# A change to a kernel

A Trainium2 kernel in raw Bass. Each change is traced through the code before it is run; then its result is given, and at the end why.

## The inputs

The reference program's inputs, by name, type and shape:

~~~text
x: float32 [6250, 256]
src: int32 [200000]
dst: int32 [200000]
L0_gnn_W: float32 [256, 256]
L0_gnn_att_src: float32 [4, 64]
L0_gnn_att_dst: float32 [4, 64]
L0_gnn_bias: float32 [256]
L0_mix_w_qkv: float32 [256, 768]
L0_mix_b_qkv: float32 [768]
L0_mix_kln_g: float32 [32]
L0_mix_kln_b: float32 [32]
L0_mix_vln_g: float32 [32]
L0_mix_vln_b: float32 [32]
L0_mix_w1: float32 [256, 256]
L0_mix_b1: float32 [256]
L0_mix_w2: float32 [256, 256]
L0_mix_b2: float32 [256]
L0_ffn_gamma: float32 [256]
L0_ffn_beta: float32 [256]
L0_ffn_Wr: float32 [256, 8]
L0_ffn_br: float32 [8]
L0_ffn_W1: float32 [8, 256, 512]
L0_ffn_b1: float32 [8, 512]
L0_ffn_W2: float32 [8, 512, 256]
L0_ffn_b2: float32 [8, 256]
~~~

## The kernel

This version passes the check below. Parts that the changes do not touch are left out, as marked.

~~~python
import math
from contextlib import ExitStack, contextmanager
import concourse.bass as bass
from concourse import mybir
P = 128
F32 = mybir.dt.float32
I32 = mybir.dt.int32
I16 = mybir.dt.int16
BF16 = mybir.dt.bfloat16
U32 = mybir.dt.uint32
ALU = mybir.AluOpType
ACT = mybir.ActivationFunctionType
# ... lines 13 to 18 left out
CHUNK = 7
# ... lines 20 to 23 left out
GE = EG * P
# ... lines 25 to 35 left out
SPARE_F = 8
PADDED = 1 << 14
COUNTED = 27
PART = 4
REACH, MORE = 21 / 128, 51 / 32
# ... lines 41 to 46 stand in the diff
    E = src.shape[0]
    NT = -(-N // P)
    TAIL = N - (NT - 1) * P
    FULL = NT - 1
# ... lines 51 to 57 left out
    HW_ = D + 2 * HEADS
# ... lines 59 to 62 left out
    NE, _, H = W1.shape
# ... lines 64 to 67 left out
    REGION = (NT + 4) * P
    NBLK = -(-((2 * N + NE * (P - 1)) // P) // 2) * 2
    SPARE = NBLK - -(-2 * N // P)
    assert NBLK <= P and NBLK >= 6
    sent_dram = nc.dram_tensor("sent_dram", (NE * REGION + max(SPARE, SPARE_F) * P, D), F32).ap()
    done_dram = nc.dram_tensor("done_dram", (NBLK * P, D), F32).ap()
    x1_dram = nc.dram_tensor("x1_dram", (NT * P, D), F32).ap()
    zero_dram = nc.dram_tensor("zero_dram", (P, D), F32).ap()
    block_table = nc.dram_tensor("block_table", (2, P), I32).ap()
    node_table = nc.dram_tensor("node_table", (NT * P, HW_), F32).ap()
    edge_src = nc.dram_tensor("edge_src", ((NSB + 1) * SB,), I32).ap()
    edge_dst_1 = nc.dram_tensor("edge_dst", ((NSB + 1) * SB + 1,), I32).ap()
    edge_dst = edge_dst_1[0:(NSB + 1) * SB]
    local_dram = nc.dram_tensor("local_dram", (GT * P, GE), BF16).ap()
    factor_dram = nc.dram_tensor("factor_dram", (NT * P + P, 3, 2 * HEADS), BF16).ap()
    xT_dram = xT
    base_dram = nc.dram_tensor("base_dram", (NT * P, D), F32).ap()
    mixed_dram = nc.dram_tensor("mixed_dram", (NT * P, D), F32).ap()
    SETS = tuple(zip((FULL,) + tuple(c - 1 for c in CUTS), CUTS + (0,)))
    spans = tuple(zip((0,) + tuple(x + 1 for x in CLOSED[:-1]), CLOSED))
# ... lines 88 to 98 left out
    mix_at, route_at, table_at, final_at = {}, {}, [], {}
    for t in range(FULL, -1, -1):
        mix_at[t] = mix_first + FULL - t
    for t in range(FULL, -1, -1):
# ... lines 103 to 105 left out
        if t < FULL:
            at = max(at, route_at[t + 1] + 1)
        if t + 3 <= FULL:
            at = max(at, route_at[t + 3] + (4 if t + 3 >= CUTS[0] else 5))
        if any(t == hi for hi, _ in SETS[1:]):
            at = max(at, table_at[-1] - 4, mix_at[0] - 3)
        route_at[t] = at
        if any(t == lo for _, lo in SETS):
            table_at.append(at + 6)
            if len(table_at) == 1:
                firsts_at = table_at[0] + 2
# ... lines 117 to 119 left out
    for z, (_, lo) in enumerate(SETS):
        first = spans[span_of[z]][0]
        routed = 2 * sum(P if t < FULL else TAIL for t in range(lo, SETS[first][0] + 1))
# ... lines 123 to 127 left out
    BLOCKS_MAX = max(set_blocks)
    GONE = -(-BLOCKS_MAX * NE // HW_)
# ... lines 130 to 138 stand in the diff
        mix_number[t] = len(job_step)
        job_at[mix_at[t]] = (len(job_step), "mix", t, 0)
        job_step[len(job_step)] = mix_at[t]
    for z in range(len(SETS)):
        at = max(table_at[z] + (7 if z else 4), max(job_at) + (1 if z else 4))
# ... lines 144 to 148 left out
    for n, kind, _, _ in job_at.values():
        same = [m for m, other, _, _ in job_at.values() if m <= n and m % 2 == n % 2]
        kinds = {m: other for m, other, _, _ in job_at.values()}
        xe_count[n] = sum(1 for m in same if kinds[m] == "block")
    tiles_in = [range(hi, lo - 1, -1) for hi, lo in SETS]
# ... lines 154 to 163 left out
    for w, (_, z) in enumerate(spans):
        for c, a in enumerate(range(SETS[z][1], SETS[spans[w][0]][0] + 1, P // NE)):
            reloc_at[table_at[z] + 6 + 2 * c] = (z, a, min(P // NE, SETS[spans[w][0]][0] + 1 - a))
# ... lines 167 to 172 left out
    for s in range(STEPS):
        if s + 1 in job_at and job_at[s + 1][1] == "block":
            turn_number[("job", job_at[s + 1][0])] = len(turn_number)
        for t in range(FULL, -1, -1):
            if route_at[t] + 3 == s:
                turn_number[("tile", t)] = len(turn_number)
        for half, after in (("low", 6), ("high", 7)):
            for t in SORTED:
                if route_at[t] + after == s:
# ... lines 182 to 189 left out
    for c in range(len(pieces)):
        extra_at[firsts_at + 3 + c] = ("piece", c)
# ... lines 192 to 196 left out
    with ExitStack() as ctx:
        def sem(name):
            return ctx.enter_context(nc.semaphore(name))
        def sb(name, shape, dt=F32, c=ctx):
            return c.enter_context(nc.sbuf_tensor(name, shape, dt))
# ... lines 202 to 215 left out
        general = sb("general", [1, 1], I32)
        share = sb("share", [P, NT, 2])
        places = sb("places", [P, NT, 2], I32)
# ... lines 219 to 231 left out
        src_all = sb("src_all", [P, NG, EG], I32, c=edge_life)
# ... lines 233 to 235 left out
        first_tile = sb("first_tile", [1, NG], I32, c=edge_life)
        first_node = sb("first_node", [1, NG], I32, c=edge_life)
        second_tile = sb("second_tile", [1, NG], I32, c=edge_life)
        W1_f = sb("W1_f", [P, NE, KT, H], c=edge_life)
        W2_f = sb("W2_f", [P, NE, HK, D], c=edge_life)
        in_W1 = lambda lo, n: W1_f[:].rearrange("p e k n -> p (e k n)")[:, lo:lo + n]
        in_W2 = lambda lo, n: W2_f[:].rearrange("p e k n -> p (e k n)")[:, lo:lo + n]
# ... lines 243 to 273 left out
        LOADS = [
# ... lines 275 to 376 left out
        def node_rows(i, rows):
            return bass.ds(i * P, rows)
# ... lines 379 to 401 left out
        with phase() as (ph, sem):
# ... lines 403 to 476 left out
            PIECES = [(c * CHUNK, (c + 1) * CHUNK) for c in range(CHUNKS - 1)] + [((CHUNKS - 1) * CHUNK, NT - 3), (NT - 3, NT)]
            SPREADS = [(0, 2), (2, CHUNK)] + [(c * CHUNK, (c + 1) * CHUNK) for c in range(1, CHUNKS)]
            spread_of = lambda t: next(n for n, (lo, hi) in enumerate(SPREADS) if lo <= t < hi)
            piece = lambda n: slice(*PIECES[n])
            raw_at = {15: 0, 17: 1, 26: 2, 30: 3, 36: 4, 42: 5}
            rows_weighed = {20: (0, 1), 31: (2, 3), 37: (4,), 43: (5,), 47: (6,)}
            with nc.Block() as block:
                @block.sync
                def _(sp):
                    def load_x(c):
                        lo, hi = c * CHUNK, min((c + 1) * CHUNK, FULL)
                        if c == 0:
                            sp.dma_start(acc[:, 0:2, 0:D], x[0:2 * P].rearrange("(t p) n -> p t n", p=P)).then_inc(x_first, 16)
                            lo = 2
                        sp.dma_start(acc[:, lo:hi, 0:D], x[lo * P:hi * P].rearrange("(t p) n -> p t n", p=P)).then_inc(x_in[c], 16)
# ... lines 492 to 494 left out
                    def keep_rows(n):
                        lo, hi = PIECES[n]
                        sp.wait_ge(exps_ready, 2 * (n + 1))
                        sp.dma_start(node_table[lo * P:hi * P].rearrange("(t p) n -> p t n", p=P),
                                     acc[:, lo:hi, 0:HW_]).then_inc(table_out, 16)
# ... lines 500 to 502 left out
                    for a, b, k in group_rows:
                        lo, hi = (k * P + a) * GE, (k * P + b) * GE
                        sp.dma_start(dst_g[a:b, k], dst[lo:hi].rearrange("(p e) -> p e", e=GE)).then_inc(dst_in, 16)
# ... lines 506 to 523 left out
                def _(pool):
# ... lines 525 to 538 left out
                def _(act):
                    def root(c):
                        lo, hi = SPREADS[c]
                        act.wait_ge(mv_ready, hi)
                        act.activation(std_x[:, lo:hi], mv_x[:, lo:hi, 1], ACT.Sqrt, bias=eps_col[:]).then_inc(std_ready, 1)
# ... lines 544 to 552 left out
                    def exponentials(n):
                        act.wait_ge(raw_kept, n + 1)
                        act.activation(acc[:, piece(n), D:D + HEADS], raw[:, piece(n), 0:HEADS], ACT.Exp).then_inc(exps_ready, 1)
                        act.activation(acc[:, piece(n), D + HEADS:HW_], raw[:, piece(n), 0:HEADS], ACT.Exp, scale=SLOPE).then_inc(exps_ready, 1)
# ... lines 557 to 563 left out
                    for t in range(NT):
                        if t < len(LOADS):
                            to, frm = LOADS[t]
                            act.dma_start(to, frm).then_inc(loads_done, 16)
# ... lines 568 to 581 left out
                def _(pe):
# ... lines 583 to 664 left out
                def _(dve):
# ... lines 666 to 675 left out
                    def inverse_deviations(c):
                        lo, hi = SPREADS[c]
                        dve.wait_ge(std_ready, c + 1)
                        dve.reciprocal(rstd_x[:, lo:hi], std_x[:, lo:hi]).then_inc(rstd_ready, 1)
# ... lines 680 to 700 left out
                    def keep_raw(n):
                        dve.wait_ge(h_copied, PIECES[n][1])
                        dve.tensor_copy(raw[:, piece(n)], acc[:, piece(n), D:HW_]).then_inc(raw_kept, 1)
# ... lines 704 to 790 left out
                    def weight_means(n):
                        cols, total, _ = kv_parts[n]
                        dve.wait_ge(qkv_centred, 2 * KT)
                        dve.tensor_reduce(total, cols, AX_X, ALU.add).then_inc(w_summed, 1)
                    def weights_centred(n):
                        cols, total, to = kv_parts[n]
                        dve.wait_ge(w_summed, n + 1)
                        for side in range(2):
                            dve.scalar_tensor_tensor(out=to[:, side * D:(side + 1) * D].rearrange("p (h c) -> p h c", h=MH),
# ... lines 800 to 925 left out
                    dve.tensor_reduce(max_part[:, 1], source_scores(piece(len(PIECES) - 1)), AX_X, ALU.max).then_inc(partial_ready, 1)
                    dve.tensor_reduce(min_part[:, 1], source_scores(piece(len(PIECES) - 1)), AX_X, ALU.min).then_inc(partial_ready, 1)
# ... lines 928 to 951 left out
        _, loop_sem = last_phase.enter_context(phase())
        loop_marks = []
        def loop_stage(ph):
            def sem(name):
                loop_marks.append(loop_sem("loop_" + name))
                return loop_marks[-1]
# ... lines 958 to 999 left out
            end_i = sb("end_i", [P, 2, NE], I32, c=ph)
            begin = sb("begin_f", [P, NE + 1], c=ph)
# ... lines 1002 to 1008 stand in the diff
            bias_parts = cells(0, (H + D) // 2).bitcast(BF16)
            bias_of = cells((H + D) // 2, NE * P // 2).bitcast(BF16).rearrange("p (e n) -> p e n", e=NE)
# ... lines 1011 to 1017 left out
            piece_first = cells(spot_ids_at + WIDEST * NT // 2, len(pieces)).bitcast(I32)[0:1]
# ... lines 1019 to 1053 left out
            sorted_home = (w2_s, weff)
            pick_home = [home.rearrange("p (h n) -> p h n", h=2) for home in (beff[:], y_tile0)]
            sort_at = 5840
            counts_s, kinds, hit_s, spots, incl, off, filled = (cells(sort_at + a, n) for a, n in (
# ... lines 1058 to 1075 left out
            gone = cells((FULL + 1 - GONE - SETS[0][1]) * HW_, BLOCKS_MAX * NE)[0:1].rearrange("p (k e) -> p k e", e=NE)
# ... lines 1077 to 1108 left out
            far_parts = [(lo, min(lo + 15, NT - NEAR)) for lo in range(0, NT - NEAR, 15)]
            den_ready, gat_ready, x1_ready, mv_ready, std_ready, xd_ready = (sem("r_" + n) for n in (
                "den_ready", "gat_ready", "x1_ready", "mv_ready", "std_ready", "xd_ready"))
            logits_done, logit_ready, gap_ready, both_ready, counted, place_ready, seen_ready, place_i_ready = (sem("r_" + n) for n in (
# ... lines 1113 to 1120 stand in the diff
            y_ready = sem("y_ready")
            dve_chain, consts_ready, after_ready, weights_f, weights_2 = (sem("f_" + n) for n in (
                "dve_chain", "consts_ready", "after_ready", "weights", "weights_2"))
# ... lines 1124 to 1127 left out
            def small_writes(s):
                return (sum(1 for n, kind, _, _ in job_at.values() if job_step[n] + (2 if kind == "mix" else 3) < s), sum(1 for t in route_at if route_at[t] + 3 < s),
                        sum(1 for t in route_at if route_at[t] + 4 < s), sum(1 for at in table_at[:1] if at - 1 < s))
            def jobs_with(s):
                return job_at[s] if s in job_at else None
            def set_of(t):
                return next(x for x, (hi, lo) in enumerate(SETS) if lo <= t <= hi)
# ... lines 1135 to 1137 left out
                return 16 * NE * sum(1 for z in CLOSED if z <= x)
            def moved_by(x):
                return sum(1 for z, _, _ in reloc_at.values() if z <= x)
# ... lines 1141 to 1147 stand in the diff
                return tile_rows(2 * e)
            def stored(u, n):
                return 16 * len(range(u, n + 1, 2))
            def on_sync(sp):
# ... lines 1152 to 1156 left out
                def node_window(s):
                    g, w = NG - 1 - s, s % WINDOWS
                    first = sp.value_load(first_node[0:1, g:g + 1], min_val=0, max_val=N)
                    if s >= WINDOWS:
                        sp.wait_ge(picked, s - WINDOWS + 1)
                    sp.dma_start(window[:, w], factor_dram[bass.ds(first, P)]).then_inc(window_in[w], 16)
# ... lines 1163 to 1195 left out
                def block_inputs(n, x, k):
                    b, u = first_block[x] + k, n % 2
                    sp.wait_ge(table_ready, 3 * (x + 1))
                    at = sp.value_load(blk_row[0:1, b:b + 1], min_val=0, max_val=NE * REGION // P + SPARE_F - 1)
                    if k == 0:
                        sp.wait_ge(ys_ready, NT)
# ... lines 1202 to 1209 stand in the diff
                        sp.wait_ge(x1_first, 16 * FIRST_KEPT)
                        sp.wait_ge(x1_out, 16 * (NT - FIRST_KEPT - SETS[0][1]))
                    if ("job", n - 2) in turn_number:
                        sp.wait_ge(x_turned, turn_number[("job", n - 2)] + 1)
                    sp.dma_start(xe[:, u], sent_dram[bass.ds(at * P, P)]).then_inc(xe_in[u], 16)
# ... lines 1215 to 1232 left out
                        x1_first if t > FULL - FIRST_KEPT else x1_out if t >= SETS[0][1] else x1_second, 16)
                def keep_sorted(t):
# ... lines 1235 to 1257 stand in the diff
                        if t < 6:
                            sp.wait_ge(ones_there, 1)
# ... lines 1260 to 1263 left out
                                     node_table[rows, 0:D].rearrange("p (h c) -> p h c", h=HEADS)).then_inc(nodes_in[u], 16)
                        sp.dma_start(node_rows_in[:, u, AW:AW + 2 * HEADS], node_table[rows, D:HW_]).then_inc(nodes_in[u], 16)
# ... lines 1266 to 1273 stand in the diff
                def x1_again(t):
                    f, rows = final_number[t], tile_rows(t)
# ... lines 1276 to 1285 left out
                with sp.If(general_value(sp) == 0):
# ... lines 1287 to 1293 left out
                    for s in range(STEPS + LAG):
# ... lines 1295 to 1302 left out
                            sp.dma_start(zero_dram, hid[:, 0:D]).then_inc(zero_out, 16)
                        for b in range(SPARE_F):
# ... lines 1305 to 1311 stand in the diff
                        for i in range(NT):
                            if i // 2 - 2 == c:
# ... lines 1314 to 1332 left out
                        for t in range(FULL, -1, -1):
                            if route_at[t] - 1 == c:
                                mixed_again(t)
# ... lines 1336 to 1342 stand in the diff
                        if c == 16:
                            split_biases()
                        if c == table_at[0]:
                            bias_rows()
                        for k in range(PAIRS):
# ... lines 1348 to 1357 stand in the diff
                            if sum_at[t] + 1 == c:
                                give(t)
                    for v in range(TAIL_SPOTS):
                        sp.wait_ge(y_out[v], 16 * sum(1 for f in range(len(final_at)) if spot_of(f) == v))
            def on_gpsimd(pool):
# ... lines 1363 to 1374 left out
                def scatter(t):
# ... lines 1376 to 1378 left out
                    for c in range(2):
                        pool.indirect_dma_start(out=sent_dram, out_offset=bass.IndirectOffsetOnAxis(ap=places[0:rows, t, c:c + 1], axis=0),
# ... lines 1381 to 1394 left out
                with pool.If(general_value(pool) == 0):
                    for s in range(STEPS + RING):
                        if s < NS:
                            gather(s)
                        for t in range(FULL, SETS[0][1] - 1, -1):
                            if route_at[t] + 7 == s:
# ... lines 1401 to 1404 left out
            def on_vector(dve):
# ... lines 1406 to 1411 left out
                def piece_at(c):
                    piece_nodes[c] = dve.value_load(piece_first[:, c:c + 1], min_val=0, max_val=P - width[pieces[c][0]])
                def keep_extra(s):
# ... lines 1415 to 1421 left out
                    if kind == "piece":
                        w = width[pieces[n][0]]
                        at = counts_of[:, bass.ds(piece_nodes.pop(n), w)]
# ... lines 1425 to 1444 left out
                def first_nodes():
                    firsts = code_rows[0:1].rearrange("p g (h j) -> p (g h) j", h=PARTS)[:, :, 0]
                    for w in widths:
                        at = [c for c, (g, _) in enumerate(pieces) if width[g] == w]
# ... lines 1449 to 1452 left out
                def edge_codes():
# ... lines 1454 to 1456 left out
                    node, high, low = code_work[0], code_work[1].bitcast(I32), code_work[2].bitcast(I32)
# ... lines 1458 to 1529 left out
                def tiles(s):
                    g = NG - 1 - s
                    tiles_of[s] = (dve.value_load(first_tile[0:1, g:g + 1], min_val=0, max_val=NT - 1),
                                   dve.value_load(second_tile[0:1, g:g + 1], min_val=0, max_val=NT))
                def add_up(s):
# ... lines 1535 to 1539 left out
                    for here, part in ((t, in_first), (t2, in_second)):
                        at = acc[:, bass.ds(here, 1), 0:AW]
# ... lines 1542 to 1583 left out
                def denominators(t):
                    i, rows = route_number(t), tile_rows(t)
                    dve.wait_ge(added, 2 * min(route_at[t], NS))
# ... lines 1587 to 1646 left out
                def sort_out(t):
                    i, n = route_number(t), sort_number(t)
                    u = i % 2
                    dve.tensor_copy(counts_s, both_counts).then_inc(place_ready, 1)
                    dve.wait_ge(place_ready, i + 1)
                    dve.tensor_tensor(kinds[:, 0], counts_s[:, 0], filled, ALU.add)
# ... lines 1653 to 1664 stand in the diff
                    pick_s = pick_home[n % 2]
                    if n == 0:
# ... lines 1667 to 1671 left out
                    then(dve.tensor_tensor(filled, filled, counts_s[:, 1], ALU.add))
                    for h in range(2):
                        dve.scalar_tensor_tensor(out=pick_s[:, h], in0=ids_here, scalar=spots[:, 1, 1 + h:2 + h], in1=pick_s[:, h],
                                                 op0=ALU.is_equal, op1=ALU.add).then_inc(pick_s_ready, 1)
                    dve.tensor_scalar(places[:, t], spots[:, :, 0], 1.0, None, ALU.mult).then_inc(place_i_ready, 1)
                def table(x):
# ... lines 1678 to 1682 left out
                    if x:
                        then(dve.tensor_tensor(pos[:], filled, region[:], ALU.subtract))
# ... lines 1685 to 1693 left out
                    then(dve.tensor_scalar(jump[:], jump[:], float(REGION // P), None, ALU.add))
                    numbers = ids_here[0:1, 0:nb]
                    then(dve.tensor_tensor(gone[:, 0:nb], numbers.unsqueeze(2).broadcast_to([1, nb, NE]),
                                           blk_end[0:1].unsqueeze(1).broadcast_to([1, nb, NE]), ALU.is_ge))
                    then(dve.tensor_reduce(blk_f[:, 0, 0:nb], gone[:, 0:nb], AX_X, ALU.add))
                    dve.tensor_scalar(blk_expert[:, b0:b0 + nb], blk_f[:, 0, 0:nb], float(NE - 1), None, ALU.min).then_inc(table_ready, 1)
                    then(dve.tensor_tensor(gone[:, 0:nb], gone[:, 0:nb], jump[0:1].unsqueeze(1).broadcast_to([1, nb, NE]), ALU.mult))
                    then(dve.tensor_reduce(blk_f[:, 1, 0:nb], gone[:, 0:nb], AX_X, ALU.add))
# ... lines 1702 to 1705 left out
                    if x in CLOSED:
                        then(dve.scalar_tensor_tensor(out=filled, in0=end_f[:], scalar=float(P), in1=region[:], op0=ALU.mult, op1=ALU.add))
# ... lines 1708 to 1711 left out
                    if x == 0:
                        then(dve.tensor_tensor(filled, pos[:], region[:], ALU.add))
# ... lines 1714 to 1724 left out
                def relocate(x, a, tiles, at):
# ... lines 1726 to 1728 left out
                    dve.wait_ge(xd_ready, sum(1 for t in route_at if route_at[t] + 2 <= at))
# ... lines 1730 to 1741 left out
                def shares(x):
                    hi, lo = SETS[x]
                    cols = slice(lo, hi + 1)
# ... lines 1745 to 1764 left out
                tile_of = {f: t for t, f in final_number.items()}
# ... lines 1766 to 1806 left out
                with dve.If(general_value(dve) == 0):
# ... lines 1808 to 1821 left out
                    then(dve.tensor_scalar(region[:], iota8[:], float(REGION), None, ALU.mult))
# ... lines 1823 to 1825 left out
                    for s in range(STEPS):
# ... lines 1827 to 1833 left out
                        if s in extra_at and extra_at[s][0] == "piece":
# ... lines 1835 to 1855 left out
                        if s == table_at[0] + 2:
# ... lines 1857 to 1862 left out
                        for t in range(FULL, -1, -1):
                            if route_at[t] + 4 == s:
                                choose(t)
                            if route_at[t] + 5 == s and t >= SETS[0][1]:
                                locate(t)
                            if route_at[t] + 5 == s and t in SORTED:
                                sort_out(t)
                        for x in range(len(SETS)):
                            if table_at[x] == s:
# ... lines 1872 to 1876 left out
                        for t in range(FULL, -1, -1):
                            if route_at[t] + 2 == s:
                                normed(t)
                            if route_at[t] + 1 == s:
                                first_sum(t)
                            if route_at[t] == s:
# ... lines 1883 to 1892 left out
                        if s + 1 in extra_at and extra_at[s + 1][0] == "piece":
# ... lines 1894 to 1899 left out
                        for x in range(len(SETS)):
                            if table_at[x] + 2 == s:
# ... lines 1902 to 1907 left out
            def on_scalar(act):
# ... lines 1909 to 1948 left out
                def take_tile(t):
                    i, rows = route_number(t), tile_rows(t)
                    act.wait_ge(x_turned, turn_number[("tile", t)] + 1)
                    if i >= 1:
# ... lines 1953 to 1970 stand in the diff
                    if n == 0:
                        act.wait_ge(down_done, NT)
                    if n >= 2:
                        act.wait_ge(sorted_out, 16 * (n - 1))
                    act.activation(sorted_home[n % 2][:, 0 if half == "low" else 1], ps_xT[:, KT * P:2 * KT * P], ACT.Copy).then_inc(xT_taken, 1)
                def exponentials(x):
                    hi, lo = SETS[x]
                    act.wait_ge(x1_first, 16 * FIRST_KEPT)
                    act.wait_ge(gap_ready, route_number(lo) + 1)
                    act.activation(ex[:, lo:hi + 1], gaps[:, lo:hi + 1], ACT.Exp).then_inc(ex_ready, 1)
# ... lines 1981 to 2022 left out
                with act.If(general_value(act) == 0):
# ... lines 2024 to 2028 left out
                    for lo, hi in far_parts:
                        act.dma_start(factor_rows[:, lo:hi], factor_parts[:, lo:hi]).then_inc(far_out, 16)
                    node_picks(1)
                    for s in range(STEPS):
                        for t in range(FULL, -1, -1):
                            if route_at[t] + 2 == s:
                                root(t)
                            if route_at[t] + 1 == s:
# ... lines 2037 to 2039 left out
                        if s + 1 in extra_at and extra_at[s + 1][0] == "piece":
# ... lines 2041 to 2062 left out
                        for t in range(FULL, -1, -1):
                            if route_at[t] + 3 == s:
                                take_tile(t)
                        for t in SORTED:
                            if route_at[t] + 6 == s:
                                take_sorted("low", t)
# ... lines 2069 to 2077 stand in the diff
                            if table_at[x] == s:
                                exponentials(x)
            def on_tensor(pe):
# ... lines 2081 to 2111 left out
                def expert_of(n, kind, a, k):
                    b = first_block[a] + k
                    pe.wait_ge(table_ready, 3 * (a + 1))
                    experts[n] = pe.value_load(blk_expert[0:1, b:b + 1], min_val=0, max_val=NE - 1)
                def up(n, kind, a, k):
# ... lines 2117 to 2124 left out
                    if kind == "block":
# ... lines 2126 to 2133 left out
                        pe.matmul(ps_up[:, :], bias_of[0:BR, bass.ds(e, 1)].rearrange("p o n -> p (o n)"), bias_parts[0:BR, 0:H], start=True, stop=False)
                        pe.wait_ge(xT_taken, turn_number[("job", n)] + 1)
                        for c in range(KT):
                            last = pe.matmul(ps_up[:, :], xnT[:, u, c], W1_f[:, bass.ds(e, 1), c], start=False, stop=(c == KT - 1))
# ... lines 2138 to 2156 left out
                def down(n, kind, a, k):
# ... lines 2158 to 2163 left out
                    if kind == "block":
# ... lines 2165 to 2167 left out
                        pe.matmul(ps_small[:, down_at], bias_of[0:BR, bass.ds(e, 1)].rearrange("p o n -> p (o n)"), bias_parts[0:BR, H:], start=True, stop=False)
                        for c in range(HK):
                            last = pe.matmul(ps_small[:, down_at], turned_rows(n, kind)[:, c], W2_f[:, bass.ds(e, 1), c], start=False, stop=(c == HK - 1))
# ... lines 2171 to 2185 left out
                def count(t):
                    i, rows = route_number(t), tile_rows(t)
                    pe.wait_ge(both_ready, i + 1)
                    if t in SORTED:
# ... lines 2190 to 2196 left out
                def sort(half, t):
                    n = sort_number(t)
                    pe.wait_ge(pick_s_ready, 2 * (n + 1))
# ... lines 2200 to 2213 left out
                def extra(kind, n):
                    number = sum(1 for at in extra_at if at < (pair_at[n] if kind == "pair" else spread_at[n] if kind == "spread"
                                                              else firsts_at + 3 + n if kind == "piece" else firsts_at))
# ... lines 2217 to 2221 left out
                    if kind == "piece":
# ... lines 2223 to 2239 left out
                with pe.If(general_value(pe) == 0):
# ... lines 2241 to 2243 left out
                    for s in range(STEPS):
# ... lines 2245 to 2262 left out
                        for t in range(FULL, -1, -1):
                            if route_at[t] + 3 == s:
                                turn_tile(t)
                        for t in SORTED:
                            if route_at[t] + 6 == s:
                                sort("low", t)
                        for t in SORTED:
                            if route_at[t] + 7 == s:
# ... lines 2271 to 2294 left out
                        for t in range(FULL, -1, -1):
                            if route_at[t] + 3 == s:
                                logits(t)
                            if route_at[t] + 4 == s:
                                count(t)
                        if table_at[0] - 1 == s:
# ... lines 2301 to 2305 left out
        def sem(name):
            return next(idle_marks)
# ... lines 2308 to 2310 left out
        def key_values_stage(ph):
            pad_row = sb("pad_row", [1, 2, PAD + 1], I32, c=ph)
# ... lines 2313 to 2510 left out
        def edges_stage(ph):
# ... lines 2512 to 2539 left out
            def on_sync(sp):
# ... lines 2541 to 2543 left out
                with sp.Fori(0, NSB) as b:
                    sp.wait_ge(g["max_free"], b + 1)
                    sp.dma_start(src_idx[:].unsqueeze(1), src_v[bass.ds(b, 1)].rearrange("b p j -> p b j")).then_inc(g["idx_in"], 16)
                    sp.dma_start(dst_row[:], edge_dst[bass.ds(b * SB, SB)].partition_broadcast(P)).then_inc(g["row_in"], 16)
                with sp.Fori(0, NSB) as b:
                    sp.wait_ge(g["max_free"], NSB + 1)
                    sp.wait_ge(g["sum_free"], b + 1)
                    sp.dma_start(src_idx[:].unsqueeze(1), src_v[bass.ds(b, 1)].rearrange("b p j -> p b j")).then_inc(g["idx_in"], 16)
                    sp.dma_start(dst_col[:].unsqueeze(1), dst_v[bass.ds(b, 1)].rearrange("b p j -> p b j")).then_inc(g["col_in"], 16)
                    sp.dma_start(dst_row[:], edge_dst[bass.ds(b * SB, SB)].partition_broadcast(P)).then_inc(g["row_in"], 16)
# ... lines 2554 to 2593 left out
            def on_vector(dve):
                def largest(b, t):
                    n = b * NT + t
                    dve.tensor_scalar(pick_n[:].rearrange("p (j e) -> p j e", j=GB), dst_row[:].rearrange("p (e j) -> p j e", j=GB),
                                      node_ids[:, bass.ds(t, 1)], None, ALU.is_equal).then_inc(g["max_pick"], 1)
# ... lines 2599 to 2609 left out
                def add_edges(b, t):
                    n = b * NT + t
                    dve.tensor_scalar(pick_n[:], dst_row[:], node_ids[:, bass.ds(t, 1)], None, ALU.is_equal).then_inc(g["pick_n_ready"], 1)
# ... lines 2613 to 2678 left out
        def routing_stage(ph):
            after = sb("after", [P, P], c=ph)
# ... lines 2681 to 2726 left out
            def on_sync(sp):
# ... lines 2728 to 2739 left out
                for b in range(SPARE):
                    sp.dma_start(sent_dram[NE * REGION + b * P:NE * REGION + (b + 1) * P], zero_rows[:]).then_inc(empty_out, 16)
# ... lines 2742 to 2750 left out
            def on_vector(dve):
# ... lines 2752 to 2893 left out
                dve.tensor_scalar(region[:], iota8[:], float(REGION), None, ALU.mult).then_inc(f_set, 1)
# ... lines 2895 to 2931 left out
            def on_scalar(act):
# ... lines 2933 to 2941 left out
                for to, frm in ((W1_s, W1.rearrange("e (k p) n -> p e k n", p=P)), (W2_s, W2.rearrange("e (k p) n -> p e k n", p=P)),
                                (fb1_b, fb1.partition_broadcast(P)), (fb2_b, fb2.partition_broadcast(P))):
                    act.dma_start(to[:], frm).then_inc(weights_in, 16)
# ... lines 2945 to 2997 left out
        def experts_stage(ph):
# ... lines 2999 to 3019 left out
            def on_sync(sp):
                LASTB = NE * REGION // P + SPARE - 1
                def load(k, u):
# ... lines 3023 to 3025 left out
                    sp.dma_start(xe[:, u], sent_dram[bass.ds(b * P, P)]).then_inc(xe_in[u], 16)
                def store(k, u):
                    sp.wait_ge(ys_ready, k + 1)
                    sp.dma_start(done_dram[bass.ds(k * P, P)], ys[:, u]).then_inc(ys_out[u], 16)
# ... lines 3030 to 3064 left out
            def on_vector(dve):
                def hidden_bias(k, u, it):
# ... lines 3067 to 3070 left out
                    dve.tensor_tensor(hb[:, u].unsqueeze(1), psA[u][:, :].unsqueeze(1), fb1_b[:, bass.ds(e, 1)], ALU.add).then_inc(hb_ready, 1)
                def result(k, u, it):
# ... lines 3073 to 3076 left out
                    dve.tensor_tensor(ys[:, u].unsqueeze(1), psC[u][:, 0:D].unsqueeze(1), fb2_b[:, bass.ds(e, 1)], ALU.add).then_inc(ys_ready, 1)
# ... lines 3078 to 3130 left out
        def collecting_stage(ph):
# ... lines 3132 to 3158 left out
            def on_vector(dve):
                def row_numbers(i, r, rows, it):
                    if later(i, 4):
                        dve.wait_ge(rows_in[r], it * 32)
                    dve.tensor_scalar(at_slot[0:rows, r].unsqueeze(1), places[0:rows, bass.ds(i, 1)], 1.0, None, ALU.mult).then_inc(at_ready, 1)
# ... lines 3164 to 3195 left out
        with nc.Block() as block:
            @block.sync
            def _(sp):
# ... lines 3199 to 3212 left out
            def _(pool):
# ... lines 3214 to 3224 left out
            def _(pe):
# ... lines 3226 to 3238 left out
            def _(act):
# ... lines 3240 to 3252 left out
            def _(dve):
# ... lines 3254 to 3304 left out
~~~

## The check

Each version is built for the chip and then run in the instruction-level simulator with its race detector on. The run must end, and the outputs must be finite and agree with the reference within bounds. A version can fail by a data race, a semaphore race, a deadlock, NaN or inf, wrong values, a read of memory that it has not written, or a refusal by the build. The simulator fills memory that was never written with NaN and refuses most reads of bytes that still belong to an earlier tile. The race detector takes semaphore waits and drains, with what follows from them, as order. Queue order serves between TensorE's matmuls and transposes, except in the row-tile case below; on another engine it does not order a compute instruction's write after an earlier compute instruction's read, whatever the distance. It also counts as data races, when nothing orders them, two engines on one PSUM bank and 32-partition quadrant, reads included; two matmuls from different row tiles of one tiling mode into one bank and quadrant; and two Pool instructions in which different Q7 cores both read or both write the same 16 partitions, the cores being counted from each operand's start partition. A wait on an engine's compute instruction covers its earlier compute instructions. Most reads of SBUF or PSUM bytes last written under another tensor's name are refused, padding included.

## Change 1, to the kernel above

~~~diff
--- before.py
+++ after.py
@@ -41,6 +41,8 @@
 KEPT_FROM = 9
 TURNED = 14
 XR = 14
+SORT_BUFS = 8
+BY_TWO = 2
 def gps_layer(nc, x, xT, src_cols, dst_cols, W_turned, att_cols, src, dst, gnn_W, att_src, att_dst, gnn_bias, w_qkv, b_qkv, kln_g, kln_b, vln_g, vln_b,
               w1, b1, w2, b2, gamma, beta, Wr, br, W1, fb1, W2, fb2, out):
     N, D = x.shape
@@ -130,9 +132,18 @@
     FIRST_KEPT = GONE + 3
     assert sum(set_blocks) <= P
     SORTED = tuple(range(SETS[0][1] - 1, -1, -1))
+    HANDS = NE // BY_TWO
+    RUSHED = tuple(t for t in SORTED if any(t == lo for _, lo in SETS[1:]) or route_at[max(t - 1, 0)] < route_at[t] + HANDS and t - 1 in (lo for _, lo in SETS[1:]))
+    piece_at_step, waiting = {}, []
+    for c in range(route_at[SORTED[0]] + 9, route_at[0] + 10):
+        waiting += [(t, k) for t in SORTED if route_at[t] + 9 == c and t not in RUSHED for k in range(HANDS)]
+        now = len(waiting) if any(route_at[t] + 9 == c for t in RUSHED) else 2 if len(waiting) > HANDS else 1
+        piece_at_step[c] = waiting[:now] + [(t, k) for t in RUSHED if route_at[t] + 9 == c for k in range(HANDS // 2)]
+        waiting = waiting[now:]
+    handed_at = {t: c for c, gone in piece_at_step.items() for t, _ in gone}
     ups_dram = nc.dram_tensor("ups_dram", (3 * NE, H), BF16).ap()
     downs_dram = nc.dram_tensor("downs_dram", (3 * NE, D), BF16).ap()
-    sorted_dram = nc.dram_tensor("sorted_dram", (4, 3 * P, D), F32).ap()
+    sorted_dram = nc.dram_tensor("sorted_dram", (SORT_BUFS, 3 * P, D), F32).ap()
     set_dram = [nc.dram_tensor(f"set_dram{w}", (span_blocks[w] * P, D), F32).ap() for w in range(len(spans))]
     job_at, job_step, mix_number, last_job = {}, {}, {}, []
     for t in range(FULL, -1, -1):
@@ -1002,7 +1013,7 @@
             blk_row = sb("blk_row", [1, P], I32, c=ph)
             blk_expert = sb("blk_expert", [1, P], I32, c=ph)
             fill_row = sb("fill_row", [1, NE], I32, c=ph)
-            cuts = sb("cuts", [1, 4, 2, NE], I32, c=ph)
+            cuts = sb("cuts", [1, SORT_BUFS, 2, NE], I32, c=ph)
             xe, ys = xin, xn
             freed = acc[:, SETS[0][1]:NT].rearrange("p t c -> p (t c)")
             cells = lambda lo, n: freed[:, lo:lo + n]
@@ -1113,8 +1124,8 @@
                 "logits_done", "logit_ready", "gap_ready", "both_ready", "counted", "place_ready", "seen_ready", "place_i_ready"))
             totals_done, total_ready, table_ready, fills_out, spare_out, x1_out = (sem("t_" + n) for n in (
                 "totals_done", "total_ready", "table_ready", "fills_out", "spare_out", "x1_out"))
-            pick_s_ready, cuts_ready, sorted_out, handed_low, handed_high, tails_out = (sem("s_" + n) for n in (
-                "pick_s_ready", "cuts_ready", "sorted_out", "handed_low", "handed_high", "tails_out"))
+            pick_s_ready, cuts_ready, sorted_out, tails_out = (sem("s_" + n) for n in ("pick_s_ready", "cuts_ready", "sorted_out", "tails_out"))
+            handed = [sem(f"s_handed{k}") for k in range(HANDS)]
             ex_ready, share_ready = sem("r_ex_ready"), sem("r_share_ready")
             rows_in, x1_in, y_out = ([sem(f"{n}{u}") for u in range(TAIL_SPOTS)] for n in ("rows_in", "x1_in", "y_out"))
             zero_out, relocated = sem("zero_out"), sem("relocated")
@@ -1141,7 +1152,7 @@
             def sort_number(t):
                 return SETS[0][1] - 1 - t
             def handed_by(t):
-                return 16 * NE // 2 * (sort_number(t) + 1)
+                return 16 * BY_TWO * (sort_number(t) + 1)
             def pair_tiles(e):
                 return range(2 * e, min(2 * e + 2, NT))
             def pair_rows(e):
@@ -1202,8 +1213,8 @@
                         for w in range(3):
                             sp.wait_ge(sent[w], 32 * scattered(w))
                         if x:
-                            sp.wait_ge(handed_low, handed_by(SETS[x][1]))
-                            sp.wait_ge(handed_high, handed_by(SETS[x][1]))
+                            for piece in range(HANDS):
+                                sp.wait_ge(handed[piece], handed_by(SETS[x][1]))
                         if filled_by(x):
                             sp.wait_ge(fills_out, filled_by(x))
                         sp.wait_ge(spare_out, 16 * SPARE_F)
@@ -1235,23 +1246,23 @@
                     n = sort_number(t)
                     sp.wait_ge(xT_taken, turn_number[("high", t)] + 1)
                     if n == 0:
-                        sp.wait_ge(tails_out, 64)
-                    if n >= 4:
-                        sp.wait_ge(handed_low, handed_by(t + 4))
-                        sp.wait_ge(handed_high, handed_by(t + 4))
-                    sp.dma_start(sorted_dram[n % 4, 0:2 * P].rearrange("(k p) n -> p k n", p=P), sorted_home[n % 2][:]).then_inc(sorted_out, 16)
-                def hand_out(t):
+                        sp.wait_ge(tails_out, 16 * SORT_BUFS)
+                    if n >= SORT_BUFS:
+                        for k in range(HANDS):
+                            sp.wait_ge(handed[k], handed_by(t + SORT_BUFS))
+                    sp.dma_start(sorted_dram[n % SORT_BUFS, 0:2 * P].rearrange("(k p) n -> p k n", p=P), sorted_home[n % 2][:]).then_inc(sorted_out, 16)
+                def hand_out(t, k):
                     n, x = sort_number(t), set_of(t)
                     sp.wait_ge(cuts_ready, 2 * (n + 1))
                     sp.wait_ge(sorted_out, 16 * (n + 1))
                     if filled_by(x if t == SETS[x][1] else x - 1):
                         sp.wait_ge(fills_out, filled_by(x if t == SETS[x][1] else x - 1))
                     if n >= 1:
-                        sp.wait_ge(handed_low, handed_by(t + 1))
-                    for e in range(NE // 2):
-                        frm = sp.value_load(cuts[0:1, n % 4, 0, e:e + 1], min_val=0, max_val=2 * P)
-                        to = sp.value_load(cuts[0:1, n % 4, 1, e:e + 1], min_val=0, max_val=NE * REGION - P)
-                        sp.dma_start(sent_dram[bass.ds(to, P)], sorted_dram[n % 4, bass.ds(frm, P)]).then_inc(handed_low, 16)
+                        sp.wait_ge(handed[k], handed_by(t + 1))
+                    for e in range(BY_TWO * k, BY_TWO * (k + 1)):
+                        frm = sp.value_load(cuts[0:1, n % SORT_BUFS, 0, e:e + 1], min_val=0, max_val=2 * P)
+                        to = sp.value_load(cuts[0:1, n % SORT_BUFS, 1, e:e + 1], min_val=0, max_val=NE * REGION - P)
+                        sp.dma_start(sent_dram[bass.ds(to, P)], sorted_dram[n % SORT_BUFS, bass.ds(frm, P)]).then_inc(handed[k], 16)
                 def pair_rows_in(k):
                     for t in pair_tiles(k):
                         u = t % 6
@@ -1266,8 +1277,8 @@
                 def fills(x):
                     sp.wait_ge(table_ready, 3 * (x + 1))
                     if x:
-                        sp.wait_ge(handed_low, handed_by(SETS[x][1] + 1))
-                        sp.wait_ge(handed_high, handed_by(SETS[x][1] + 1))
+                        for k in range(HANDS):
+                            sp.wait_ge(handed[k], handed_by(SETS[x][1] + 1))
                     for e in range(NE):
                         at = sp.value_load(fill_row[0:1, e:e + 1], min_val=0, max_val=NE * REGION - P)
                         sp.dma_start(sent_dram[bass.ds(at, P)], zero_dram).then_inc(fills_out, 16)
@@ -1305,7 +1316,7 @@
                             if s == LAG + 3 + b:
                                 sp.wait_ge(zero_out, 16)
                                 sp.dma_start(sent_dram[NE * REGION + b * P:NE * REGION + (b + 1) * P], zero_dram).then_inc(spare_out, 16)
-                        for v in range(4):
+                        for v in range(SORT_BUFS):
                             if s == LAG + 3 + SPARE_F + v:
                                 sp.dma_start(sorted_dram[v, 2 * P:3 * P], zero_dram).then_inc(tails_out, 16)
                         c = s - LAG
@@ -1336,7 +1347,7 @@
                             if route_at[t] + 3 == c and t >= KEPT_FROM:
                                 keep_x1(t)
                         for x in CLOSED:
-                            if max(table_at[x], route_at[SETS[x][1] + 1] + 10) == c:
+                            if max(table_at[x], handed_at[SETS[x][1] + 1] + 1) == c:
                                 fills(x)
                         if c == 8:
                             given_biases()
@@ -1348,10 +1359,10 @@
                             if pair_at[k] - 3 == c:
                                 pair_rows_in(k)
                         for t in SORTED:
-                            if route_at[t] + 9 == c:
-                                hand_out(t)
                             if route_at[t] + 8 == c:
                                 keep_sorted(t)
+                        for t, k in piece_at_step.get(c, ()):
+                            hand_out(t, k)
                         for t in final_at:
                             if final_at[t] == c and t >= KEPT_FROM:
                                 x1_again(t)
@@ -1653,12 +1664,12 @@
                     then(dve.tensor_tensor_scan(incl, counts_s[:, 1], counts_s[:, 1], 0.0, ALU.add, ALU.bypass))
                     then(dve.tensor_tensor(off, incl, counts_s[:, 1], ALU.subtract))
                     then(dve.tensor_tensor(kinds[:, 1], counts_s[:, 0], off, ALU.add))
-                    if n >= 4:
-                        dve.wait_ge(handed_low, handed_by(t + 4))
-                        dve.wait_ge(handed_high, handed_by(t + 4))
-                    dve.tensor_copy(cuts[:, n % 4, 0], off[0:1]).then_inc(cuts_ready, 1)
+                    if n >= SORT_BUFS:
+                        for k in range(HANDS):
+                            dve.wait_ge(handed[k], handed_by(t + SORT_BUFS))
+                    dve.tensor_copy(cuts[:, n % SORT_BUFS, 0], off[0:1]).then_inc(cuts_ready, 1)
                     then(dve.tensor_scalar(kinds[:, 2], kinds[:, 1], float(-P), None, ALU.add))
-                    dve.tensor_copy(cuts[:, n % 4, 1], filled[0:1]).then_inc(cuts_ready, 1)
+                    dve.tensor_copy(cuts[:, n % SORT_BUFS, 1], filled[0:1]).then_inc(cuts_ready, 1)
                     then(dve.tensor_tensor(hit_s, chosen[:, u].unsqueeze(2).broadcast_to([P, 2, 3, NE]),
                                            kinds.unsqueeze(1).broadcast_to([P, 2, 3, NE]), ALU.mult))
                     then(dve.tensor_reduce(spots, hit_s, AX_X, ALU.add))
@@ -1953,18 +1964,18 @@
                         act.wait_ge(logits_done, i)
                     act.activation(xdT[:, :, 0:rows], ps_xT[:, KT * P:2 * KT * P].rearrange("p (k n) -> p k n", k=KT)[:, :, 0:rows],
                                    ACT.Copy).then_inc(xT_taken, 1)
-                def hand_out_rest(t):
+                def hand_out_rest(t, k):
                     n, x = sort_number(t), set_of(t)
                     act.wait_ge(cuts_ready, 2 * (n + 1))
                     act.wait_ge(sorted_out, 16 * (n + 1))
                     if filled_by(x if t == SETS[x][1] else x - 1):
                         act.wait_ge(fills_out, filled_by(x if t == SETS[x][1] else x - 1))
                     if n >= 1:
-                        act.wait_ge(handed_high, handed_by(t + 1))
-                    for e in range(NE // 2, NE):
-                        frm = act.value_load(cuts[0:1, n % 4, 0, e:e + 1], min_val=0, max_val=2 * P)
-                        to = act.value_load(cuts[0:1, n % 4, 1, e:e + 1], min_val=0, max_val=NE * REGION - P)
-                        act.dma_start(sent_dram[bass.ds(to, P)], sorted_dram[n % 4, bass.ds(frm, P)]).then_inc(handed_high, 16)
+                        act.wait_ge(handed[k], handed_by(t + 1))
+                    for e in range(BY_TWO * k, BY_TWO * (k + 1)):
+                        frm = act.value_load(cuts[0:1, n % SORT_BUFS, 0, e:e + 1], min_val=0, max_val=2 * P)
+                        to = act.value_load(cuts[0:1, n % SORT_BUFS, 1, e:e + 1], min_val=0, max_val=NE * REGION - P)
+                        act.dma_start(sent_dram[bass.ds(to, P)], sorted_dram[n % SORT_BUFS, bass.ds(frm, P)]).then_inc(handed[k], 16)
                 def take_sorted(half, t):
                     n = sort_number(t)
                     act.wait_ge(x_turned, turn_number[(half, t)] + 1)
@@ -2069,9 +2080,10 @@
                         for t in SORTED:
                             if route_at[t] + 7 == s:
                                 take_sorted("high", t)
-                        for t in SORTED:
+                        for t in RUSHED:
                             if route_at[t] + 10 == s:
-                                hand_out_rest(t)
+                                for k in range(HANDS // 2, HANDS):
+                                    hand_out_rest(t, k)
                         if jobs_with(s - 2) and jobs_with(s - 2)[1] == "mix":
                             lift(jobs_with(s - 2)[0], jobs_with(s - 2)[2])
                         for x in range(len(SETS)):
~~~

### Trace

1. The hunks, in order.
 - Constants `SORT_BUFS = 8` and `BY_TWO = 2`.
 - Schedule tables `HANDS`, `RUSHED`, `piece_at_step` and `handed_at`. `sorted_dram` goes from 4 to 8 slots.
 - `cuts` goes from 4 to 8 slots.
 - `handed_low` and `handed_high` become the list `handed[k]`; `handed_by` becomes `16 * BY_TWO * (n + 1)`.
 - The `block_inputs` waits go over all pieces.
 - `keep_sorted` waits, slots and `tails_out` count change; `hand_out(t, k)` handles two experts.
 - The waits of `fills` and the step at which `fills` is issued change.
 - The zero-tail loop runs over 8 slots.
 - On the sync queue, `keep_sorted` now comes before `hand_out`, and the pieces come from `piece_at_step`.
 - `sort_out` on VectorE has new slot numbers and waits.
 - `hand_out_rest(t, k)` on ScalarE runs for `RUSHED` only, with k in the upper half.

2. Size and names. `iota8` and the expert-wide rows suggest NE = 8, so HANDS = 4. `cuts` grows from 4·2·8·4 = 256 B to 512 B per partition, which is small. Semaphores go from two to four. The total in use is not printed. `sorted_dram` grows in HBM only. Each `cuts` slot is written by two `tensor_copy` before `cuts_ready` reaches 2(n+1), and both hand-out functions wait for that.

3. Zero tails. Is each of the 8 tails written before it is read? The writes are issued at s = LAG+11 to LAG+18, each adding 16 to `tails_out`. `keep_sorted` with n = 0 waits for 16·8 = 128, the full total. Every hand-out waits for a `sorted_out` that comes after it. The tails are covered.

4. Piece coverage. For a non-rushed t, (t, 0) to (t, 3) all enter `waiting`. For a rushed t, sync takes k = 0, 1 and ScalarE takes k = 2, 3. Tile 0 is the `lo` of the last set, so it is rushed. The range ends at route_at[0]+9 inclusive and flushes what is left. Each tile therefore gives each `handed[k]` two DMAs, 32 counts: 32 after n = 0, 64 after n = 1, 32(n+1) after the last. `handed_by` agrees.

5. Can two tiles' increments meet one wait on `handed[k]`? Both functions do `wait_ge(handed[k], handed_by(t + 1))` before issuing tile n's pair, which is the full total of all earlier increments. The 128-row writes of one expert stay in order the same way, as expert e is always in piece e//2, whichever queue issues it. This is closed by that wait.

6. Slot reuse. For n = 8, `keep_sorted` and `sort_out` wait for handed_by(t+8) = 32 on all four pieces, so slot 0 of `sorted_dram` and `cuts` has been read. Could sync wait for pieces it has not issued yet? Three tiles in about five steps bring 12 pieces against 10 drained, so the backlog grows by about 2 per five steps and is flushed at each set end. Reaching 28 waiting pieces is not plausible.

7. `fills(x)` against `hand_out(lo, k)`, which waits for `fills_out`. If lo+1 is rushed, `handed_at[lo+1]+1` is route_at[lo+1]+10, as before, and at most route_at[lo]+9; `fills` stands earlier in the step. Only a gap of 4 or more with a backlog could hold it past that, and the lines that would create such a gap (103 to 105) are left out. `handed_at[SETS[0][1] + 1]` would be a missing key if 0 were in `CLOSED`. But the guard `if filled_by(...)` with x-1 = 0 suggests that it is not. The value is not printed.

8. Now `sorted_out`, one semaphore for all `keep_sorted` DMAs, 16 each. Before the change, one step ran `hand_out(t)` at route_at[t]+9 and only then `keep_sorted(t')` at route_at[t']+8. Since routes are at least one step apart, `wait_ge(sorted_out, 16 * (n + 1))` always stood on the sync queue before the DMA of n+1 was issued. Never were two sorted stores in flight.

9. After the change, do two sorted stores overlap at a wait? Take gap 1: route_at[n] = r, route_at[n+1] = r+1. At c = r+8, store n is issued. At c = r+9, `keep_sorted` of n+1 comes first and issues store n+1; `hand_out` of n then waits for 16(n+1). The wait inside `keep_sorted` is on `xT_taken`. That needs ScalarE's `take_sorted("high", n+1)`, whose own wait is `sorted_out >= 16n`, covering stores 0 to n-1 only. That wait does not cover store n, and for n+1 < 8 there is no `handed` wait at all; only where the next gap is 1 too does `take_sorted("low", n+2)`, with its wait for 16(n+1), stand before that high half on ScalarE and cover store n.

10. Does a gap of 2 avoid this? Start with an empty `waiting` at step a. 4 pieces, 1 goes; a+1: 3, 1 goes; a+2: 2+4 = 6, 2 go, both of tile n; a+3: 4, 1 goes, the first of tile n+1. `keep_sorted(n+2)` also falls on a+3 and is issued first. So `hand_out(n+1, 0)` waits for 16(n+2) with store n+2 already out. Only gaps of 3 throughout would escape, and the rule of three tiles in five steps is tighter than that.

11. What does the wait then prove? The Trainium skill's DMA page says that each of the engines adds 1 on its own, that completion is not FIFO per issuing engine, and that two DMAs in flight on one semaphore let "wait sem ≥ 16·(k+1)" pass early. For n = 0, if stores 0 and 1 were in flight together, a value of 16 could be 12 from store 0 and 4 from store 1. Then the hand-out would read slot 0 of `sorted_dram` before it has landed. `take_sorted` has the same flaw: its wait for 16(n-1) is met with stores n-2 and n-1 both in flight, and it guards the overwrite of `sorted_home[n % 2]`.

12. Elsewhere the printed code keeps one semaphore per slot (`xe_in[u]`, `window_in[w]`, `nodes_in[u]`), waits for full totals, or orders the later DMAs after the earlier total (`handed[k]`). Nothing printed closes the overlap on `sorted_out`.

13. Weighing. The deeper ring, the split `handed[k]` and the zero tails hold. The swap of `keep_sorted` before `hand_out`, with the delayed pieces, leaves `sorted_out` waits that increments of a later store can meet, on nearly any route spacing. The resulting early read of `sorted_dram` is the same fault seen as data, but it shows first as the ambiguous wait. The deadlock and missing-key cases of step 7 rest on unseen values. A semaphore race is the forecast.

Verdict before the run: it fails with a semaphore race (chance of passing: 22 in 100).

### Result

The version failed with a semaphore race.

~~~text
SemaphoreRace: Activation (I-38000) waits for semaphore $219 loop_s_sorted_out >= 32, which can be met by SP (I-4414) (incremented it to 32) and also by SP (I-4512) (incremented it to 48): on hardware the wait may pass after either.
~~~

## Trying a fix

Steps 8 to 11 found it. Activation's wait for `sorted_out` >= 32 counts stores 0 and 1; SP I-4512, reaching 48, is store 2 already in flight. One wait for `16 * n` in `keep_sorted` orders the increments for every waiter on both queues.

~~~diff
--- before.py
+++ after.py
@@ -1248,4 +1248,6 @@
                     if n == 0:
                         sp.wait_ge(tails_out, 16 * SORT_BUFS)
+                    else:
+                        sp.wait_ge(sorted_out, 16 * n)
                     if n >= SORT_BUFS:
                         for k in range(HANDS):
~~~

Store n is now issued only after all earlier stores have landed, so each uncounted increment comes after the counted ones. The wait needs only stores already issued on the sync queue, so it adds no cycle; totals, slots and delayed pieces stay. The remaining risk is a second fault hidden by this stop, such as the placing of `fills` against the delayed pieces or the `handed` waits, which rests partly on left-out lines. A pass is likely. Chance of passing: 85 in 100.

The patched version passed the check.

The run confirms that the patch clears the report and that no second fault shows in the simulator; the patched version was not run on a chip. The patch cures the fault: every store increment now follows all earlier ones. It orders more than the buffers need, since two stores could use different halves of `sorted_home`, and gives up the overlap that the change allowed. The first kernel had none. The new slots and delayed pieces stay.

## Why change 1 failed

An uncounted increment is safe when it is ordered after the wait, or after the increments that the wait counted. In the first kernel `hand_out(t)` stood on SP before the next `keep_sorted`, so its full wait supplied that order. The Trainium skill's DMA page tells why it matters: a DMA's 16 increments arrive separately. A chip could overwrite `sorted_home` before it is stored, or hand out rows that have not landed.

The trace in hindsight. The forecast was right. Steps 8, 9 and 11 decided it: lost queue order, then the shared count. The message's wait is likely the second one in step 11, "its wait for 16(n-1)", at n = 3; the n = 0 example there is not the reported wait.

Step 10 is false in "Only gaps of 3 throughout would escape": gaps of 4 or more escape as well, and so does one gap of 2 from an empty `waiting` if only gaps of 3 or more follow. The three-tiles rule is also only a lower bound, with further terms left out, so the printed lines do not bear out "on nearly any route spacing" in step 13. The run shows that this schedule has such a spacing.

Steps 6 and 7 rest on unprinted spacing and `CLOSED`. The patched version keeps those lines, so its passing run settles the deadlock and missing-key doubts for this schedule.

To carry over. When DMA issues are reordered or delayed on a queue, list each wait that used to stand between two DMAs incrementing the same semaphore. For every wait that counts the earlier one and not the later one, check that the later increment is still ordered after that wait or after the increments it counts. If it is not, restore such an order or give the two DMAs separate semaphores.
